# A change to a kernel

A Trainium2 kernel in raw Bass for eight cores. Each change is traced through the code before it is run; then its result is given, and at the end why.

## The inputs

From the reference program:

~~~python
kernel_name = 'mk_sandwich_d1_jaxref_2048_b9e46c'
def setup_inputs(seed: int = 0):
    np.random.seed(seed)
    _w = jnp.asarray
    def _L0_attn_setup():
        import jax, jax.numpy as jnp
        import numpy as np
        B, N, E, H = (1, 4096, 2048, 16)
        D = E // H
        DEGREE = 4
        LN_EPS = 1e-05
        ROPE_BASE = 10000.0
        def rope_cos_sin(n, d):
            inv_freq = 1.0 / ROPE_BASE ** (jnp.arange(0, d, 2, dtype=jnp.float32) / d)
            t = jnp.arange(n, dtype=jnp.float32)[:, None] * inv_freq[None, :]
            return (jnp.cos(t), jnp.sin(t))
        def apply_rope(x, cos, sin):
            x1, x2 = jnp.split(x, 2, axis=-1)
            c = cos[None, :, None, :]
            s = sin[None, :, None, :]
            return jnp.concatenate([x1 * c - x2 * s, x1 * s + x2 * c], axis=-1)
        def layernorm(x, scale, bias, eps=LN_EPS):
            m = jnp.mean(x, axis=-1, keepdims=True)
            v = jnp.var(x, axis=-1, keepdims=True)
            return (x - m) * jax.lax.rsqrt(v + eps) * scale + bias
        def polynomial_attention(q, k, v, degree, is_causal):
            a = jnp.einsum('bhnd,bhmd->bhnm', q, k) ** degree
            if is_causal:
                a = jnp.tril(a)
            denom = jnp.sum(a, axis=-1, keepdims=True)
            return jnp.einsum('bhnm,bhmd->bhnd', a / denom, v)
        key = jax.random.key(seed)
        k0, k1, k2 = jax.random.split(key, 3)
        x = jax.random.normal(k0, (B, N, E), dtype=jnp.float32)
        w_qkv = jax.random.normal(k1, (E, 3 * E), dtype=jnp.float32) * (1.0 / np.sqrt(E))
        w_out = jax.random.normal(k2, (E, E), dtype=jnp.float32) * (1.0 / np.sqrt(E))
        ln_scale = jnp.ones((D,), dtype=jnp.float32)
        ln_bias = jnp.zeros((D,), dtype=jnp.float32)
        return {'x': x, 'w_qkv': w_qkv, 'w_out': w_out, 'ln_scale': ln_scale, 'ln_bias': ln_bias}
    _L0_attn_in = _L0_attn_setup()
    def _L0_ffn_setup():
        import jax, jax.numpy as jnp
        import numpy as np
        def binarize_weight(w):
            alpha = jnp.mean(jnp.abs(w), axis=tuple(range(1, w.ndim)), keepdims=True)
            bw = jnp.where(w >= 0, 1.0, -1.0) * alpha
            return jax.lax.stop_gradient(bw - w) + w
        key = jax.random.key(seed)
        k1, k2, k3 = jax.random.split(key, 3)
        in_features, out_features = (2048, 2048)
        x = jax.random.normal(k1, (8, 2048, in_features), dtype=jnp.float32)
        std = np.sqrt(2.0 / out_features).astype(np.float32)
        weight = jax.random.normal(k2, (out_features, in_features), dtype=jnp.float32) * std
        bias = jax.random.normal(k3, (out_features,), dtype=jnp.float32) * 0.01
        return {'x': x, 'weight': weight, 'bias': bias}
    _L0_ffn_in = _L0_ffn_setup()
    _d = {
        "L0_attn_x": _L0_attn_in["x"],
        "L0_attn_w_qkv": _L0_attn_in["w_qkv"],
        "L0_attn_w_out": _L0_attn_in["w_out"],
        "L0_attn_ln_scale": _L0_attn_in["ln_scale"],
        "L0_attn_ln_bias": _L0_attn_in["ln_bias"],
        "L0_ffn_weight": _L0_ffn_in["weight"],
        "L0_ffn_bias": _L0_ffn_in["bias"],
    }
    _x0 = _d["L0_attn_x"]
    _d["L0_attn_x"] = jax.random.normal(jax.random.fold_in(jax.random.key(seed), 1), (8, 2048, 2048), dtype=_x0.dtype)
    del _x0
    return _d
~~~

## The kernel

This version passes the check below. Parts that the changes do not touch are left out, as marked.

~~~python
import contextlib
import numpy as np
import ml_dtypes
import concourse.bass as bass
import concourse.mybir as mybir
from concourse.ap import AP
from concourse.bass_utils import run_bass_kernel_spmd
F32 = mybir.dt.float32
BF16 = mybir.dt.bfloat16
FP8 = mybir.dt.float8e4
AOT = mybir.AluOpType
ACTF = mybir.ActivationFunctionType
AX = mybir.AxisListType
N = 2048
E = 2048
H = 16
D = 128
MC = 16
KC = 16
NB = 4
EPS = 1e-5
LAG = 4
BLAG = 2
def by_partition(table):
    n = table.shape[1]
    return np.ascontiguousarray(
        table.reshape(16, 128, n).transpose(1, 0, 2).reshape(128, 16 * n))
def by_head(w):
    parts = w.reshape(KC, 128, 3, H, D).transpose(3, 1, 0, 2, 4)
    return np.ascontiguousarray(parts.reshape(H, 128, KC * 384))
def host_consts():
    inv = 1.0 / (10000.0 ** (np.arange(0, D, 2, dtype=np.float32) / D))
    t = np.arange(N, dtype=np.float32)[:, None] * inv[None, :]
    cos = np.cos(t).astype(np.float32)
    sin = np.sin(t).astype(np.float32)
    return {
        "ctab": by_partition(np.concatenate([cos, cos], 1)).astype(ml_dtypes.bfloat16),
        "stab": by_partition(np.concatenate([-sin, sin], 1)).astype(ml_dtypes.bfloat16),
        "ident": np.eye(128, dtype=np.float32).astype(ml_dtypes.bfloat16),
        "tri": np.triu(np.ones((128, 128), np.float32)).astype(ml_dtypes.bfloat16),
    }
class Seen:
    def __init__(self, eng):
        self.eng = eng
        self.top = {}
    def wait_ge(self, sem, value):
        if value > self.top.get(sem.name, 0):
            self.eng.wait_ge(sem, value)
            self.top[sem.name] = value
def unit(h, i, j):
    return h * 40 + 2 * i * (i + 1) + j
def width(i, j):
    return 512 - 128 * max(0, j - 4 * i)
def squared_by_vector(h, u):
    return u % 4 != 0 if h == H - 1 else h == H - 2 and u % 2 == 1
def attention_steps(h):
    order = [(i, j) for i in range(NB) for j in range(4 * i + 4)]
    slot, place = [], 0
    for k, (i, j) in enumerate(order):
        place = max(place + (3 if j == 0 and i > 0 else 0), k + LAG)
        slot.append(place)
        place += 0 if j % 2 == 0 else 1
    done = 0
    for k in range(max(slot) + 1):
        if k < len(order):
            i, j = order[k]
            yield 0.35 + 0.65 * width(i, j) / 512, ("s", h, i, j)
        while done < len(order) and slot[done] <= k:
            i, j = order[done]
            yield 0.0, ("pv", h, i, j)
            if j == 4 * i + 1 or j == 4 * i + 3:
                yield 0.0, ("epi", h, i, (j - 4 * i) // 2)
                if j == 4 * i + 3 and (h == H - 1 or i == NB - 1):
                    yield 0.0, ("spill", h, i, 0)
            done += 1
def steps():
    for p in range(1, H + 2):
        ua = list(attention_steps(p - 2)) if p >= 2 else []
        total = sum(weight for weight, _ in ua)
        done, ia, normed = 0.0, 0, 0
        if 1 <= p <= H:
            yield ("stats", p - 1, 0, 0)
        for m in range(MC):
            if 1 <= p <= H:
                while normed < min(MC, (m + 1) * (16 / 13 if p < H else 4)):
                    yield ("norm", p - 1, normed, 0)
                    normed += 1
                if m == (12 if p < H else 3):
                    yield ("final", p - 1, 0, 0)
                if m == (15 if p < H else 8):
                    yield ("gain", p - 1, 0, 0)
            for q in range(4):
                if p < H:
                    yield ("qkv", p, m, q)
                while ia < len(ua) and done <= total * (4 * m + q + 1) / 64:
                    done += ua[ia][0]
                    yield ua[ia][1]
                    ia += 1
            if m == 1 and 1 <= p and p + 1 < H:
                yield ("wload", p + 1, 0, 0)
            if m == 2 and p == 1:
                yield ("fwload", 0, 0, 0)
            if m == 8 and 1 <= p <= H:
                yield ("fwsign", p - 1, 0, 0)
            if m == 4 and 1 <= p < H:
                yield ("fwload", p, 0, 0)
            if p == H - 1 and 1 <= m <= 11:
                yield ("wout", m - 1, 0, 0)
            if p == H + 1 and m in (4, 9):
                yield ("alpha", m // 5, 0, 0)
            if m == 14 and 1 <= p <= H:
                yield ("fwstore", p - 1, 0, 0)
        while ia < len(ua):
            yield ua[ia][1]
            ia += 1
        if p == H - 1:
            for m in range(11, MC):
                yield ("wout", m, 0, 0)
def build_nc():
    nc = bass.Bass("TRN2", target_bir_lowering=False)
    xh = nc.dram_tensor("xb", [N, E], F32, kind="ExternalInput")
    wqkv = nc.dram_tensor("wqkv", [H, 128, KC * 384], F32, kind="ExternalInput")
    wout = nc.dram_tensor("wout", [E, E], F32, kind="ExternalInput")
    gam = nc.dram_tensor("gam", [D], F32, kind="ExternalInput")
    bet = nc.dram_tensor("bet", [D], F32, kind="ExternalInput")
    fwt = nc.dram_tensor("fwt", [E, E], F32, kind="ExternalInput")
    fb = nc.dram_tensor("fb", [E], F32, kind="ExternalInput")
    ctabh = nc.dram_tensor("ctab", [128, MC * D], BF16, kind="ExternalInput")
    stabh = nc.dram_tensor("stab", [128, MC * D], BF16, kind="ExternalInput")
    identh = nc.dram_tensor("ident", [128, 128], BF16, kind="ExternalInput")
    trih = nc.dram_tensor("tri", [128, 128], BF16, kind="ExternalInput")
    out_h = nc.dram_tensor("out", [N, E], F32, kind="ExternalOutput")
    attn_h = nc.dram_tensor("attn_sc", [MC, 128, H, 128], BF16, kind="Internal")
    sgn_h = nc.dram_tensor("sgn_sc", [E, E], FP8, kind="Internal")
    with contextlib.ExitStack() as top:
        TE = top.enter_context
        def sem(name):
            return TE(nc.semaphore(name))
        LNXT = TE(nc.sbuf_tensor("LNXT", [128, KC * N], BF16))
        GAM = TE(nc.sbuf_tensor("GAM", [128, 1], F32))
        BET = TE(nc.sbuf_tensor("BET", [128, 1], F32))
        CP = TE(nc.sbuf_tensor("CP", [128, 8], F32))
        ACC = TE(nc.sbuf_tensor("ACC", [128, E], F32))
        ONE = TE(nc.sbuf_tensor("ONE", [128, 128], F32))
        CS = TE(nc.sbuf_tensor("CS", [128, 2 * MC * 128], BF16))
        CT, ST = CS[:, 0:MC * 128], CS[:, MC * 128:2 * MC * 128]
        ALPHB = CS.bitcast(F32)
        WH0 = TE(nc.sbuf_tensor("WH0", [128, KC * 384], BF16))
        AT = [WH0[:, i * N:(i + 1) * N] for i in range(3)]
        QR = TE(nc.sbuf_tensor("QR", [128, MC * 256], F32))
        BST = TE(nc.sbuf_tensor("BST", [128, 24], F32))
        OST = TE(nc.sbuf_tensor("OST", [128, 24], F32))
        BM = [TE(nc.sbuf_tensor(f"BM{i}", [128, 8], F32)) for i in range(5)]
        OM = [TE(nc.sbuf_tensor(f"OM{i}", [128, 8], F32)) for i in range(2)]
        CM = [TE(nc.sbuf_tensor(f"CM{i}", [128, 8], F32)) for i in range(2)]
        P0 = TE(nc.psum_tensor("P0", [128, 2048], F32))
        P1 = TE(nc.psum_tensor("P1", [128, 2048], F32))
        PB, PC = P0, P1
        PS = [P0[:, i * 512:(i + 1) * 512] for i in range(4)]
        PQ = [P1[:, i * 512:(i + 1) * 512] for i in range(2)]
        PV = P1[:, 1024:2048]
        C_ZERO, C_I128, C_I2048, C_EPS, C_TWO, C_ONE = 0, 1, 2, 3, 4, 5
        def cp(col):
            return CP[:, col:col + 1]
        with contextlib.ExitStack() as sA:
            TA = sA.enter_context
            TRI = TA(nc.sbuf_tensor("TRI", [128, 128], BF16))
            RINV = [TA(nc.sbuf_tensor(f"RINV{i}", [128, 16], F32)) for i in range(2)]
            IDENT = TA(nc.sbuf_tensor("IDENT", [128, 128], BF16))
            OUTH = TA(nc.sbuf_tensor("OUTH", [128, 2 * N], BF16))
            AFM = TA(nc.sbuf_tensor("AFM", [128, 2 * N], BF16))
            XB = [TA(nc.sbuf_tensor(f"XB{i}", [128, E], F32)) for i in range(2)]
            LNC = TA(nc.sbuf_tensor("LNC", [128, 2 * E], BF16))
            XST = TA(nc.sbuf_tensor("XST", [128, 24], F32))
            XM = [TA(nc.sbuf_tensor(f"XM{i}", [128, 8], F32)) for i in range(2)]
            WH = [WH0, TA(nc.sbuf_tensor("WH1", [128, KC * 384], BF16))]
            T1 = [TA(nc.sbuf_tensor(f"T1{i}", [128, 256], F32)) for i in range(2)]
            T2 = [TA(nc.sbuf_tensor(f"T2{i}", [128, 256], F32)) for i in range(2)]
            QST = TA(nc.sbuf_tensor("QST", [128, 192], F32))
            MEANS = TA(nc.sbuf_tensor("MEANS", [128, 32], F32))
            RQ = TA(nc.sbuf_tensor("RQ", [128, 32], F32))
            SMA = TA(nc.sbuf_tensor("SMA", [128, 32], F32))
            SMB = TA(nc.sbuf_tensor("SMB", [128, 32], F32))
            SMC = TA(nc.sbuf_tensor("SMC", [128, 32], F32))
            QN = TA(nc.sbuf_tensor("QN", [128, MC * 256], BF16))
            QFM = [TA(nc.sbuf_tensor(f"QFM{i}", [128, N], BF16)) for i in range(2)]
            KFM = [TA(nc.sbuf_tensor(f"KFM{i}", [128, N], BF16)) for i in range(2)]
            VPAD = [TA(nc.sbuf_tensor(f"VPAD{i}", [128, MC * 129], BF16))
                    for i in range(2)]
            S4B = [TA(nc.sbuf_tensor(f"S4B{i}", [128, 512], BF16)) for i in range(5)]
            S4B += [LNC[:, 2064 + i * 512:2064 + (i + 1) * 512] for i in range(3)]
            def vpad(h, off, n):
                if h % 3 < 2:
                    return VPAD[h % 3][:, off:off + n]
                return LNC[:, off:off + n]
            XIN = [XB[0][:], XB[1][:], QN.bitcast(F32)[:], OUTH.bitcast(F32)[:],
# ... lines 197 to 203 left out
        with contextlib.ExitStack() as sB:
            TB = sB.enter_context
            SW = TB(nc.sbuf_tensor("SW", [128, KC * E], FP8))
            X = [QR[:, 0:E], QR[:, E:2 * E]]
            X += [TB(nc.sbuf_tensor(f"X{i}", [128, E], F32)) for i in range(2, 5)]
            Y = TB(nc.sbuf_tensor("Y", [128, E], F32))
            JUNK = TB(nc.sbuf_tensor("JUNK", [128, E], BF16))
            LN2C = [TB(nc.sbuf_tensor(f"LN2C{i}", [128, E], BF16)) for i in range(2)]
            L2F = [TB(nc.sbuf_tensor(f"L2F{i}", [128, E], BF16)) for i in range(3)]
# ... lines 213 to 219 left out
        d_l2 = [sem(f"d_l2{i}") for i in range(3)]
        d_out = [sem(f"d_out{i}") for i in range(5)]
        d_ct, d_st, d_tri = sem("d_ct"), sem("d_st"), sem("d_tri")
        d_id = sem("d_id")
        d_x = [sem(f"d_x{i}") for i in range(5)]
        d_w = [sem(f"d_w{i}") for i in range(2)]
        d_qk = [sem(f"d_qk{k}") for k in range(2)]
        d_at = [sem(f"d_at{i}") for i in range(2)]
        d_as = [sem(f"d_as{i}") for i in range(2)]
        d_fw = [sem(f"d_fw{i}") for i in range(2)]
        d_fs = [sem(f"d_fs{i}") for i in range(2)]
        consts, ones = sem("consts"), sem("ones")
        xst, xag, xsd, xrc, xnm = sem("xst"), sem("xag"), sem("xsd"), sem("xrc"), sem("xnm")
        lnc, xtr, xev = sem("lnc"), sem("xtr"), sem("xev")
        pq, t1s, t2s, vp, qr = sem("pq"), sem("t1s"), sem("t2s"), sem("vp"), sem("qr")
        qst, hst, hsd, qn, qf = sem("qst"), sem("hst"), sem("hsd"), sem("qn"), sem("qf")
        ps, s2, s4, tri, pvd = sem("ps"), sem("s2"), sem("s4"), sem("tri"), sem("pvd")
        s4v, rin, oh = sem("s4v"), sem("rin"), sem("oh")
# ... lines 238 to 254 left out
        def rows_landed(c):
            return (d_ae[c], 16) if c < 3 else (d_ar[c % 3], 16 * (c // 3))
        def x_landed(c):
            if c < 2:
                return d_xe[c], 16
            return d_xr[c % 5], 16 * (c // 5 + (0 if c % 5 < 2 else 1))
        def stage_a_over(w):
            w.wait_ge(pvd, 640)
            w.wait_ge(oh, 256)
            w.wait_ge(d_qk[1], 256)
            w.wait_ge(ala, 16)
            w.wait_ge(d_as[0], 128)
            w.wait_ge(d_as[1], 176)
            w.wait_ge(d_fs[0], 128)
            w.wait_ge(d_fs[1], 128)
        def row_steps():
            for c in range(MC + BLAG):
                if c < MC:
                    yield ("proj", c)
                if c >= BLAG:
                    yield ("ffn", c - BLAG)
        def tensor_program(t):
            w = Seen(t)
            def project(h, m, b):
                par, n = h % 2, h * 16 + m
                if b == 0:
                    w.wait_ge(xev, 2 * (m + 1))
                    w.wait_ge(d_w[par], 16 * (h // 2 + 1))
                    w.wait_ge(vp, n - 1)
                for kc in range(4 * b, 4 * b + 4):
# ... lines 285 to 292 left out
            for k in range(MC + 2):
# ... lines 294 to 297 left out
                if 0 <= m < MC:
                    w.wait_ge(lnc, m + 1)
                    for half in range(2):
                        w.wait_ge(xev, 2 * (m - 1) + half + 1)
                        for kc in range(8 * half, 8 * half + 8):
                            mm = t.matmul(P0[:, kc * 128:(kc + 1) * 128],
# ... lines 304 to 307 left out
            for kind, h, a, b in steps():
                if kind == "qkv":
                    project(h, a, b)
                elif kind == "s":
                    i, j = a, b
                    par, u = h % 2, unit(h, i, j)
                    s0 = 512 - width(i, j)
                    w.wait_ge(qf, 2 * (h + 1))
                    w.wait_ge(s2, u - 3)
                    t.matmul(PS[u % 4][:, 0:512 - s0],
                             KFM[par][:, j * 128:(j + 1) * 128],
                             QFM[par][:, i * 512 + s0:(i + 1) * 512],
                             start=True, stop=True).then_inc(ps, 1)
                elif kind == "pv":
                    i, j = a, b
                    u = unit(h, i, j)
# ... lines 324 to 377 left out
        def wc_plane(kc):
            return XB0B[:, 0:E] if kc % 2 == 0 else XB1B[:, E:2 * E]
        def bits_plane(kc):
            return XB0U[:, 0:E] if kc % 2 == 0 else XB1U[:, E:2 * E]
        def sg_plane(kc):
            return XB0E[:, 2 * E + (kc % 2) * E:2 * E + (kc % 2 + 1) * E]
        def vector_program(v):
# ... lines 385 to 395 left out
            def rope(h, m):
                n, b = h * 16 + m, m % 2
                w.wait_ge(pq, n + 1)
                v.tensor_tensor(T1[b][:], PQ[b][:, 0:256],
                                AP(CS, m * 128, [[2 * MC * 128, 128], [0, 2], [1, 128]]),
                                AOT.mult).then_inc(t1s, 1)
                v.tensor_tensor(T2[b][:],
                                AP(P1, b * 512 + 64, [[2048, 128], [128, 2], [-64, 2], [1, 64]]),
                                AP(CS, (MC + m) * 128,
                                   [[2 * MC * 128, 128], [0, 2], [1, 128]]),
                                AOT.mult).then_inc(t2s, 1)
                w.wait_ge(t1s, n + 1)
                w.wait_ge(t2s, n + 1)
                v.tensor_tensor(QR[:, m * 256:(m + 1) * 256], T1[b][:], T2[b][:],
                                AOT.add).then_inc(qr, 1)
                w.wait_ge(qr, n + 1)
                w.wait_ge(hst, 7 * h)
                for k in range(2):
                    col = 2 * m + k
                    o = m * 256 + k * 128
                    v.bn_stats(QST[:, col * 6:col * 6 + 6],
                               QR[:, o:o + 128]).then_inc(qst, 1)
            for k in range(MC + 3):
                if k < MC:
# ... lines 420 to 424 left out
                if 1 <= k <= MC:
                    xm = XM[(k - 1) % 2]
                    w.wait_ge(xsd, k)
                    v.reciprocal(xm[:, 3:4], xm[:, 2:3]).then_inc(xrc, 1)
                    w.wait_ge(xrc, k)
                    v.tensor_scalar(xm[:, 4:5], xm[:, 0:1], xm[:, 3:4], -1.0, AOT.mult,
                                    AOT.mult).then_inc(xnm, 1)
                if k < MC:
                    w.wait_ge(xst, 4 * (k + 1))
# ... lines 434 to 441 left out
            w.wait_ge(xtr, 32)
            v.memset(AP(LNC, 128, [[2 * E, 128], [129, 16], [1, 1]]), 1.0).then_inc(ones, 1)
            w.wait_ge(lnc, 16)
            w.wait_ge(d_gam, 16)
            w.wait_ge(d_bet, 16)
            for kind, h, a, bb in steps():
                par = h % 2
                if kind == "qkv" and bb == 3:
                    rope(h, a)
                elif kind == "stats":
                    w.wait_ge(qst, 32 * (h + 1))
                    me, ve, mo, vo = (AP(QST, k, [[192, 128], [6, 32]]) for k in (1, 2, 4, 5))
                    v.tensor_tensor(SMA[:], me, mo, AOT.add).then_inc(hst, 1)
                    v.tensor_tensor(SMB[:], me, mo, AOT.subtract).then_inc(hst, 1)
                    v.tensor_tensor(SMC[:], ve, vo, AOT.add).then_inc(hst, 1)
                    w.wait_ge(hst, 7 * h + 2)
                    v.tensor_tensor(SMB[:], SMB[:], SMB[:], AOT.mult).then_inc(hst, 1)
                    v.tensor_scalar(MEANS[:], SMA[:], 0.5, None, AOT.mult,
                                    AOT.bypass).then_inc(hst, 1)
                    w.wait_ge(hst, 7 * h + 4)
                    v.scalar_tensor_tensor(SMC[:], SMB[:], 32.0, SMC[:], AOT.mult,
                                           AOT.add).then_inc(hst, 1)
                    w.wait_ge(hsd, h + 1)
                    v.reciprocal(RQ[:], SMB[:]).then_inc(hst, 1)
                elif kind == "norm":
                    m = a
                    w.wait_ge(hst, 7 * h + 7)
                    for k in range(2):
                        col = 2 * m + k
                        o = m * 256 + k * 128
                        w.wait_ge(d_qk[k], 16 * h)
                        v.tensor_scalar(
                            QN[:, k * N + m * 128:k * N + m * 128 + 128],
                            QR[:, o:o + 128], MEANS[:, col:col + 1], RQ[:, col:col + 1],
                            AOT.subtract, AOT.mult).then_inc(qn, 1)
                elif kind == "gain":
                    for k, fm in ((0, QFM), (1, KFM)):
                        w.wait_ge(d_qk[k], 16 * (h + 1))
                        v.tensor_scalar(fm[par][:], fm[par][:], GAM[:], BET[:], AOT.mult,
                                        AOT.add).then_inc(qf, 1)
                elif kind == "s" and squared_by_vector(h, unit(h, a, bb)):
                    u, nj = unit(h, a, bb), width(a, bb)
                    w.wait_ge(s2, u + 1)
                    w.wait_ge(pvd, u - 7)
                    v.tensor_tensor(S4B[u % 8][:, 0:nj], S2B[u % 4][:, 0:nj],
                                    S2B[u % 4][:, 0:nj], AOT.mult).then_inc(s4v, 1)
                elif kind == "epi":
                    i, half = a, bb
                    blk = i * 4 + 2 * half
                    w.wait_ge(pvd, unit(h, i, 4 * i + 2 * half + 1) + 1)
                    v.reciprocal(RINV[par][:, blk:blk + 2],
                                 AP(P1, 1024 + half * 512 + 128, [[2048, 128], [256, 2]])
                                 ).then_inc(rin, 1)
                    w.wait_ge(rin, 8 * h + 2 * i + half + 1)
                    w.wait_ge(d_at[par], 16 * (h // 2))
                    for sub in range(2 * half, 2 * half + 2):
                        o = par * N + (i * 4 + sub) * 128
                        v.tensor_scalar(OUTH[:, o:o + 128],
                                        PV[:, 256 * sub:256 * sub + 128],
                                        RINV[par][:, i * 4 + sub:i * 4 + sub + 1], None,
                                        AOT.mult, AOT.bypass).then_inc(oh, 1)
                elif kind == "fwsign":
                    kc = h
# ... lines 505 to 513 left out
                    w.wait_ge(ala, kc)
                    v.tensor_tensor(ACC[:], wpl, ACC[:], AOT.add).then_inc(ala, 1)
                elif kind == "alpha":
                    w.wait_ge(pal, h + 1)
# ... lines 518 to 521 left out
            for kind, c in row_steps():
                if kind == "proj":
# ... lines 524 to 532 left out
                    w.wait_ge(bsd, c + 1)
                    v.reciprocal(bm[:, 3:4], bm[:, 2:3]).then_inc(brc, 1)
                    w.wait_ge(brc, c + 1)
                    w.wait_ge(*x_landed(c))
                    v.scalar_tensor_tensor(x[:], PB[:], bm[:, 3:4], x[:], AOT.mult,
                                           AOT.add).then_inc(o1, 1)
                    v.tensor_scalar(bm[:, 4:5], bm[:, 0:1], bm[:, 3:4], -1.0, AOT.mult,
                                    AOT.mult).then_inc(bnm, 1)
                    w.wait_ge(o1, c + 1)
                    w.wait_ge(oag, c)
# ... lines 543 to 547 left out
                    w.wait_ge(osd, c + 1)
                    v.reciprocal(om[:, 3:4], om[:, 2:3]).then_inc(orc, 1)
                    w.wait_ge(orc, c + 1)
                    stage_a_over(w)
                    w.wait_ge(d_l2[(c - 2) % 3], 16 * ((c - 2) // 3 + 1))
                    v.tensor_scalar(LN2C[c % 2][:], x[:], om[:, 0:1], om[:, 3:4],
                                    AOT.subtract, AOT.mult).then_inc(l2c, 1)
                else:
                    bm, cm, x = BM[c % 5], CM[c % 2], X[c % 5]
                    w.wait_ge(d_bias, 16)
                    for nb in range(4):
                        w.wait_ge(pc, 4 * c + nb + 1)
                        w.wait_ge(fin, c)
                        v.tensor_tensor(Y[:, nb * 512:(nb + 1) * 512],
                                        PC[:, nb * 512:(nb + 1) * 512],
                                        ALPHB[:, nb * 512:(nb + 1) * 512],
                                        AOT.mult).then_inc(mul, 1)
                    w.wait_ge(mul, 4 * (c + 1))
                    v.scalar_tensor_tensor(Y[:], Y[:], 0.0, ACC[:], AOT.add, AOT.add,
# ... lines 567 to 571 left out
                    v.tensor_tensor(cm[:, 5:6], cm[:, 4:5], cm[:, 4:5],
                                    AOT.mult).then_inc(cst, 1)
                    w.wait_ge(cst, 6 * c + 2)
                    w.wait_ge(ysq, c + 1)
                    v.scalar_tensor_tensor(cm[:, 2:3], cm[:, 1:2], 1.0 / 2048.0, cm[:, 5:6],
                                           AOT.mult, AOT.subtract).then_inc(cst, 1)
                    w.wait_ge(csd, c + 1)
                    v.reciprocal(cm[:, 3:4], cm[:, 6:7]).then_inc(cst, 1)
                    w.wait_ge(cst, 6 * c + 4)
                    v.tensor_scalar(cm[:, 5:6], cm[:, 4:5], cm[:, 3:4], -1.0, AOT.mult,
                                    AOT.mult).then_inc(cst, 1)
                    w.wait_ge(cst, 6 * c + 5)
                    w.wait_ge(bnm, c + 1)
                    v.tensor_tensor(cm[:, 7:8], cm[:, 5:6], bm[:, 4:5],
                                    AOT.add).then_inc(cst, 1)
                    w.wait_ge(xsh, c + 1)
                    v.scalar_tensor_tensor(x[:], Y[:], cm[:, 3:4], x[:], AOT.mult,
                                           AOT.add).then_inc(fin, 1)
        def scalar_program(s):
            w = Seen(s)
            w.wait_ge(consts, 6)
            def values(h, m):
                w.wait_ge(t2s, h * 16 + m + 1)
                w.wait_ge(pvd, 40 * (h - 2))
                s.activation(vpad(h, m * 129, 128), PQ[m % 2][:, 256:384],
                             ACTF.Identity).then_inc(vp, 1)
            for k in range(MC + 3):
                if 2 <= k < MC + 2:
                    for half in range(2):
                        w.wait_ge(xtr, 2 * (k - 2) + half + 1)
                        o = (k - 2) * E + half * 1024
                        s.activation(LNXT[:, o:o + 1024],
                                     P0[:, half * 1024:(half + 1) * 1024],
                                     ACTF.Identity).then_inc(xev, 1)
                if 1 <= k <= MC:
                    m = k - 1
                    w.wait_ge(xnm, m + 1)
                    w.wait_ge(xtr, 2 * (m - 1))
                    s.activation(LNC[:, (m % 2) * E:(m % 2 + 1) * E], XIN[m % 5],
                                 ACTF.Identity, bias=XM[m % 2][:, 4:5],
                                 scale=XM[m % 2][:, 3:4]).then_inc(lnc, 1)
                if k < MC:
                    xm = XM[k % 2]
                    w.wait_ge(xag, k + 1)
                    s.activation(xm[:, 2:3], xm[:, 1:2], ACTF.Sqrt,
                                 bias=cp(C_EPS)).then_inc(xsd, 1)
                if k >= 3:
                    values(0, k - 3)
            for kind, h, a, bb in steps():
                if kind == "qkv" and bb == 3:
                    values(h, a)
                elif kind == "stats":
                    w.wait_ge(hst, 7 * h + 6)
                    s.activation(SMB[:], SMC[:], ACTF.Sqrt, bias=cp(C_EPS),
                                 scale=1.0 / 128.0).then_inc(hsd, 1)
                elif kind == "s":
                    i, j = a, bb
                    u, nj = unit(h, i, j), width(i, j)
                    w.wait_ge(ps, u + 1)
                    if u >= 4:
                        w.wait_ge(*s4_at[u - 4])
                    s.activation(S2B[u % 4][:, 0:nj], PS[u % 4][:, 0:nj],
                                 ACTF.Square).then_inc(s2, 1)
                    if not squared_by_vector(h, u):
                        w.wait_ge(s2, u + 1)
                        w.wait_ge(pvd, u - 7)
                        s.activation(S4B[u % 8][:, 0:nj], S2B[u % 4][:, 0:nj],
                                     ACTF.Square).then_inc(s4, 1)
            for kind, c in row_steps():
                if kind == "proj":
                    bm, om = BM[c % 5], OM[c % 2]
                    w.wait_ge(bag, c + 1)
                    s.activation(bm[:, 2:3], bm[:, 1:2], ACTF.Sqrt,
                                 bias=cp(C_EPS)).then_inc(bsd, 1)
                    w.wait_ge(oag, c + 1)
                    s.activation(om[:, 2:3], om[:, 1:2], ACTF.Sqrt,
                                 bias=cp(C_EPS)).then_inc(osd, 1)
                else:
                    cm, x = CM[c % 2], X[c % 5]
# ... lines 651 to 656 left out
                    s.activation(cm[:, 6:7], cm[:, 2:3], ACTF.Sqrt,
                                 bias=cp(C_EPS)).then_inc(csd, 1)
                    w.wait_ge(cst, 6 * c + 6)
                    s.activation(x[:], x[:], ACTF.Identity,
                                 bias=cm[:, 7:8]).then_inc(xsh, 1)
        def gpsimd_program(g):
            w = Seen(g)
            def wload(h):
                w.wait_ge(pq, 16 * (h - 1))
                g.dma_start(out=WH[h % 2][:], in_=wqkv[h, :, :]).then_inc(d_w[h % 2], 16)
# ... lines 667 to 677 left out
            for kind, h, a, b in steps():
                if kind == "wload":
                    wload(h)
                elif kind == "s" and b - 4 * a >= 0:
# ... lines 682 to 684 left out
                    g.tensor_tensor(S4B[u % 8][:, 0:128], S4B[u % 8][:, 0:128], TRI[:],
                                    AOT.mult).then_inc(tri, 1)
                elif kind == "fwload":
                    kc = h
                    w.wait_ge(lnc, 16)
                    w.wait_ge(ala, kc - 1)
                    g.dma_start(out=wc_plane(kc),
                                in_=fwt[kc * 128:(kc + 1) * 128, :]
                                ).then_inc(d_fw[kc % 2], 16)
                elif kind == "fwstore":
                    kc = h
                    w.wait_ge(sg, kc + 1)
                    g.dma_start(out=sgn_h[kc * 128:(kc + 1) * 128, :],
                                in_=sg_plane(kc)).then_inc(d_fs[kc % 2], 16)
                elif kind == "wout":
                    w.wait_ge(pq, 240 + h + 1)
                    if h >= 11:
                        w.wait_ge(d_qk[1], 240)
                    g.dma_start(out=LNXT[:, h * E:(h + 1) * E],
                                in_=wout[h * 128:(h + 1) * 128, :]).then_inc(d_wo, 16)
            stage_a_over(w)
            g.dma_start(out=X[2][:], in_=xh[256:384, :]).then_inc(d_xr[2], 16)
            g.dma_start(out=AP(SW, 0, [[KC * E, 128], [E, 16], [1, E]]),
                        in_=AP(sgn_h, 0, [[E, 128], [E * 128, 16], [1, E]])
                        ).then_inc(d_sw, 16)
            for c in (3, 4):
                g.dma_start(out=X[c][:], in_=xh[c * 128:(c + 1) * 128, :]
                            ).then_inc(d_xr[c], 16)
            w.wait_ge(pal, 2)
            g.dma_start(out=ACC[:], in_=AP(fb, 0, [[0, 128], [1, E]])).then_inc(d_bias, 16)
            for kind, c in row_steps():
                if kind == "proj":
# ... lines 717 to 730 left out
            for k in range(5):
                w.wait_ge(d_out[k], 16 * len(range(k, MC, 5)))
        def sync_program(y):
            w = Seen(y)
            for c in range(MC):
                w.wait_ge(lnc, c - 4)
                y.dma_start(out=XIN[c % 5], in_=xh[c * 128:(c + 1) * 128, :]
                            ).then_inc(d_x[c % 5], 16)
            for kind, h, a, b in steps():
                par = h % 2
                if kind == "final":
                    w.wait_ge(qn, 32 * (h + 1))
                    w.wait_ge(ps, 40 * (h - 1))
                    for k, fm in ((0, QFM), (1, KFM)):
                        y.dma_start_transpose(
                            AP(fm[par], 0, [[N, 128], [128, 16], [1, 128]]),
                            QN[:, k * N:(k + 1) * N]).then_inc(d_qk[k], 16)
                elif kind == "spill":
                    first, blocks = (4 * a, 4) if h == H - 1 else (0, MC)
                    turn = h // 2 + (a if h == H - 1 else 0)
                    place = par * N + first * 128
                    w.wait_ge(oh, 16 * h + first + blocks)
                    w.wait_ge(d_as[par], 16 * (h // 2))
                    y.dma_start_transpose(
                        AP(AFM, place, [[2 * N, 128], [128, blocks], [1, 128]]),
                        AP(OUTH, place, [[2 * N, 128], [128, blocks], [1, 128]])
                    ).then_inc(d_at[par], 16)
                    w.wait_ge(d_at[par], 16 * (turn + 1))
                    y.dma_start(out=AP(attn_h, first * 128 * H * 128 + h * 128,
                                       [[H * 128, 128], [128 * H * 128, blocks], [1, 128]]),
                                in_=AP(AFM, place, [[2 * N, 128], [128, blocks], [1, 128]])
                                ).then_inc(d_as[par], 16)
                    if h == H - 1 and a == 1:
                        w.wait_ge(qn, 512)
                        for c in range(2):
                            y.dma_start(out=X[c][:], in_=xh[c * 128:(c + 1) * 128, :]
# ... lines 767 to 783 left out
        block = TE(nc.Block())
        @block.tensor
        def _(t):
            tensor_program(t)
        @block.vector
        def _(v):
            vector_program(v)
        @block.scalar
        def _(s):
            scalar_program(s)
        @block.gpsimd
        def _(g):
            gpsimd_program(g)
        @block.sync
        def _(y):
            sync_program(y)
    return nc
_CACHE = {}
# ... lines 802 to 808 left out
    base = {
        "wqkv": by_head(np.asarray(L0_attn_w_qkv, np.float32)),
        "wout": np.ascontiguousarray(np.asarray(L0_attn_w_out, np.float32)),
        "gam": np.ascontiguousarray(np.asarray(L0_attn_ln_scale, np.float32)),
        "bet": np.ascontiguousarray(np.asarray(L0_attn_ln_bias, np.float32)),
        "fwt": np.ascontiguousarray(np.asarray(L0_ffn_weight, np.float32).T),
# ... lines 815 to 823 left out
~~~

## The check

Each version is built for the chip and then run in the instruction-level simulator with its race detector on. The run must end, and the outputs must be finite and agree with the reference within bounds. A version can fail by a data race, a semaphore race, a deadlock, NaN or inf, wrong values, a read of memory that it has not written, or a refusal by the build. The simulator fills memory that was never written with NaN and refuses most reads of bytes that still belong to an earlier tile.

## Change 1, to the kernel above

~~~diff
--- before.py
+++ after.py
@@ -52,7 +52,8 @@
 def width(i, j):
     return 512 - 128 * max(0, j - 4 * i)
 def squared_by_vector(h, u):
-    return u % 4 != 0 if h == H - 1 else h == H - 2 and u % 2 == 1
+    k = u % 40
+    return h == H - 1 and (k % 2 == 1 if k < 12 else k % 4 != 0)
 def attention_steps(h):
     order = [(i, j) for i in range(NB) for j in range(4 * i + 4)]
     slot, place = [], 0
@@ -73,49 +74,78 @@
                 if j == 4 * i + 3 and (h == H - 1 or i == NB - 1):
                     yield 0.0, ("spill", h, i, 0)
             done += 1
+def progress(g):
+    return (g - 25) * 7 / 106 if g < 131 else (g - 19) / 16
+def normal_steps(p, m):
+    late = p - 1
+    if p == 1:
+        plan = {0: [("stats", 0, 0), ("norm", 0, 0, 4)], 1: [("norm", 0, 4, 8)],
+                2: [("final", 0, 0)], 3: [("stats", 0, 1), ("norm", 0, 8, 12)],
+                4: [("norm", 0, 12, 16)], 5: [("final", 0, 1)], 6: [("gain", 0, 0)],
+                8: [("gain", 0, 1)]}
+    elif p < H:
+        plan = {0: [("stats", late, 1)], 1: [("gain", late, 0), ("norm", late, 8, 10)],
+                2: [("norm", late, 10, 12)], 3: [("norm", late, 12, 14)],
+                4: [("norm", late, 14, 16)], 5: [("final", late, 1)], 7: [("gain", late, 1)]}
+    else:
+        plan = {0: [("gain", late, 0), ("stats", late, 1), ("norm", late, 8, 12)],
+                1: [("norm", late, 12, 16), ("final", late, 1)], 7: [("gain", late, 1)]}
+    if p < H:
+        for k, place in enumerate((8, 9, 10, 11, 12, 13, 14)):
+            first, end = min(8, 2 * k - 2), min(8, 2 * k)
+            if k == 0:
+                plan[place] = plan.get(place, []) + [("stats", p, 0)]
+            elif first < end:
+                plan[place] = [("norm", p, first, end)]
+            elif place == 14:
+                plan[place] = [("final", p, 0)]
+    for one in plan.get(m, []):
+        if one[0] == "norm":
+            for block in range(one[2], one[3]):
+                yield ("norm", one[1], block, 0)
+        else:
+            yield one + (0,)
 def steps():
-    for p in range(1, H + 2):
-        ua = list(attention_steps(p - 2)) if p >= 2 else []
-        total = sum(weight for weight, _ in ua)
-        done, ia, normed = 0.0, 0, 0
-        if 1 <= p <= H:
-            yield ("stats", p - 1, 0, 0)
-        for m in range(MC):
-            if 1 <= p <= H:
-                while normed < min(MC, (m + 1) * (16 / 13 if p < H else 4)):
-                    yield ("norm", p - 1, normed, 0)
-                    normed += 1
-                if m == (12 if p < H else 3):
-                    yield ("final", p - 1, 0, 0)
-                if m == (15 if p < H else 8):
-                    yield ("gain", p - 1, 0, 0)
+    stream = []
+    for h in range(H):
+        one = list(attention_steps(h))
+        total = sum(weight for weight, _ in one)
+        stream += [(weight / total, step) for weight, step in one]
+    done, at = 0.0, 0
+    yield ("fwload", 0, 0, 0)
+    yield ("fwload", 1, 0, 0)
+    for p in range(1, H + 1):
+        for m in range(MC if p < H else MC + 4):
+            yield from normal_steps(p, m)
             for q in range(4):
                 if p < H:
                     yield ("qkv", p, m, q)
-                while ia < len(ua) and done <= total * (4 * m + q + 1) / 64:
-                    done += ua[ia][0]
-                    yield ua[ia][1]
-                    ia += 1
-            if m == 1 and 1 <= p and p + 1 < H:
+                while at < len(stream) and done < progress(16 * p + m + (q + 1) / 4) - 1e-6:
+                    done += stream[at][0]
+                    yield stream[at][1]
+                    at += 1
+            if m == 1 and p + 1 < H:
                 yield ("wload", p + 1, 0, 0)
-            if m == 2 and p == 1:
-                yield ("fwload", 0, 0, 0)
-            if m == 8 and 1 <= p <= H:
-                yield ("fwsign", p - 1, 0, 0)
-            if m == 4 and 1 <= p < H:
-                yield ("fwload", p, 0, 0)
+            if m == 6 and p == 1:
+                yield ("fwsign", 0, 0, 0)
+                yield ("fwstore", 0, 0, 0)
+            if p < H:
+                if m == 4 and p + 1 < H:
+                    yield ("fwload", p + 1, 0, 0)
+                if m == 14:
+                    yield ("fwsign", p, 0, 0)
+                if m == 15:
+                    yield ("fwstore", p, 0, 0)
             if p == H - 1 and 1 <= m <= 11:
                 yield ("wout", m - 1, 0, 0)
-            if p == H + 1 and m in (4, 9):
+            if p == H and m == 8:
+                for kc in range(11, KC):
+                    yield ("wout", kc, 0, 0)
+            if p == H and m in (4, 9):
                 yield ("alpha", m // 5, 0, 0)
-            if m == 14 and 1 <= p <= H:
-                yield ("fwstore", p - 1, 0, 0)
-        while ia < len(ua):
-            yield ua[ia][1]
-            ia += 1
-        if p == H - 1:
-            for m in range(11, MC):
-                yield ("wout", m, 0, 0)
+    while at < len(stream):
+        yield stream[at][1]
+        at += 1
 def build_nc():
     nc = bass.Bass("TRN2", target_bir_lowering=False)
     xh = nc.dram_tensor("xb", [N, E], F32, kind="ExternalInput")
@@ -261,7 +291,7 @@
         def stage_a_over(w):
             w.wait_ge(pvd, 640)
             w.wait_ge(oh, 256)
-            w.wait_ge(d_qk[1], 256)
+            w.wait_ge(d_qk[1], 512)
             w.wait_ge(ala, 16)
             w.wait_ge(d_as[0], 128)
             w.wait_ge(d_as[1], 176)
@@ -312,7 +342,7 @@
                     i, j = a, b
                     par, u = h % 2, unit(h, i, j)
                     s0 = 512 - width(i, j)
-                    w.wait_ge(qf, 2 * (h + 1))
+                    w.wait_ge(qf, 4 * h + (2 if i < 2 else 4))
                     w.wait_ge(s2, u - 3)
                     t.matmul(PS[u % 4][:, 0:512 - s0],
                              KFM[par][:, j * 128:(j + 1) * 128],
@@ -409,7 +439,7 @@
                 v.tensor_tensor(QR[:, m * 256:(m + 1) * 256], T1[b][:], T2[b][:],
                                 AOT.add).then_inc(qr, 1)
                 w.wait_ge(qr, n + 1)
-                w.wait_ge(hst, 7 * h)
+                w.wait_ge(hst, 7 * (2 * h - 1 + m // 8))
                 for k in range(2):
                     col = 2 * m + k
                     o = m * 256 + k * 128
@@ -449,35 +479,39 @@
                 if kind == "qkv" and bb == 3:
                     rope(h, a)
                 elif kind == "stats":
-                    w.wait_ge(qst, 32 * (h + 1))
-                    me, ve, mo, vo = (AP(QST, k, [[192, 128], [6, 32]]) for k in (1, 2, 4, 5))
-                    v.tensor_tensor(SMA[:], me, mo, AOT.add).then_inc(hst, 1)
-                    v.tensor_tensor(SMB[:], me, mo, AOT.subtract).then_inc(hst, 1)
-                    v.tensor_tensor(SMC[:], ve, vo, AOT.add).then_inc(hst, 1)
-                    w.wait_ge(hst, 7 * h + 2)
-                    v.tensor_tensor(SMB[:], SMB[:], SMB[:], AOT.mult).then_inc(hst, 1)
-                    v.tensor_scalar(MEANS[:], SMA[:], 0.5, None, AOT.mult,
+                    base, cols = 7 * (2 * h + a), slice(16 * a, 16 * a + 16)
+                    w.wait_ge(qst, 32 * h + 16 * (a + 1))
+                    me, ve, mo, vo = (AP(QST, 96 * a + k, [[192, 128], [6, 16]])
+                                      for k in (1, 2, 4, 5))
+                    v.tensor_tensor(SMA[:, cols], me, mo, AOT.add).then_inc(hst, 1)
+                    v.tensor_tensor(SMB[:, cols], me, mo, AOT.subtract).then_inc(hst, 1)
+                    v.tensor_tensor(SMC[:, cols], ve, vo, AOT.add).then_inc(hst, 1)
+                    w.wait_ge(hst, base + 2)
+                    v.tensor_tensor(SMB[:, cols], SMB[:, cols], SMB[:, cols],
+                                    AOT.mult).then_inc(hst, 1)
+                    v.tensor_scalar(MEANS[:, cols], SMA[:, cols], 0.5, None, AOT.mult,
                                     AOT.bypass).then_inc(hst, 1)
-                    w.wait_ge(hst, 7 * h + 4)
-                    v.scalar_tensor_tensor(SMC[:], SMB[:], 32.0, SMC[:], AOT.mult,
-                                           AOT.add).then_inc(hst, 1)
-                    w.wait_ge(hsd, h + 1)
-                    v.reciprocal(RQ[:], SMB[:]).then_inc(hst, 1)
+                    w.wait_ge(hst, base + 4)
+                    v.scalar_tensor_tensor(SMC[:, cols], SMB[:, cols], 32.0, SMC[:, cols],
+                                           AOT.mult, AOT.add).then_inc(hst, 1)
+                    w.wait_ge(hsd, 2 * h + a + 1)
+                    v.reciprocal(RQ[:, cols], SMB[:, cols]).then_inc(hst, 1)
                 elif kind == "norm":
-                    m = a
-                    w.wait_ge(hst, 7 * h + 7)
+                    m, half = a, a // 8
+                    w.wait_ge(hst, 7 * (2 * h + half + 1))
                     for k in range(2):
                         col = 2 * m + k
                         o = m * 256 + k * 128
-                        w.wait_ge(d_qk[k], 16 * h)
+                        w.wait_ge(d_qk[k], 16 * (2 * h + half - 1))
                         v.tensor_scalar(
                             QN[:, k * N + m * 128:k * N + m * 128 + 128],
                             QR[:, o:o + 128], MEANS[:, col:col + 1], RQ[:, col:col + 1],
                             AOT.subtract, AOT.mult).then_inc(qn, 1)
                 elif kind == "gain":
                     for k, fm in ((0, QFM), (1, KFM)):
-                        w.wait_ge(d_qk[k], 16 * (h + 1))
-                        v.tensor_scalar(fm[par][:], fm[par][:], GAM[:], BET[:], AOT.mult,
+                        w.wait_ge(d_qk[k], 16 * (2 * h + a + 1))
+                        part = fm[par][:, a * 1024:(a + 1) * 1024]
+                        v.tensor_scalar(part, part, GAM[:], BET[:], AOT.mult,
                                         AOT.add).then_inc(qf, 1)
                 elif kind == "s" and squared_by_vector(h, unit(h, a, bb)):
                     u, nj = unit(h, a, bb), width(a, bb)
@@ -621,9 +655,9 @@
                 if kind == "qkv" and bb == 3:
                     values(h, a)
                 elif kind == "stats":
-                    w.wait_ge(hst, 7 * h + 6)
-                    s.activation(SMB[:], SMC[:], ACTF.Sqrt, bias=cp(C_EPS),
-                                 scale=1.0 / 128.0).then_inc(hsd, 1)
+                    w.wait_ge(hst, 7 * (2 * h + a) + 6)
+                    s.activation(SMB[:, 16 * a:16 * a + 16], SMC[:, 16 * a:16 * a + 16],
+                                 ACTF.Sqrt, bias=cp(C_EPS), scale=1.0 / 128.0).then_inc(hsd, 1)
                 elif kind == "s":
                     i, j = a, bb
                     u, nj = unit(h, i, j), width(i, j)
@@ -699,7 +733,7 @@
                 elif kind == "wout":
                     w.wait_ge(pq, 240 + h + 1)
                     if h >= 11:
-                        w.wait_ge(d_qk[1], 240)
+                        w.wait_ge(d_qk[1], 512)
                     g.dma_start(out=LNXT[:, h * E:(h + 1) * E],
                                 in_=wout[h * 128:(h + 1) * 128, :]).then_inc(d_wo, 16)
             stage_a_over(w)
@@ -739,12 +773,13 @@
             for kind, h, a, b in steps():
                 par = h % 2
                 if kind == "final":
-                    w.wait_ge(qn, 32 * (h + 1))
+                    w.wait_ge(qn, 32 * h + 16 * (a + 1))
                     w.wait_ge(ps, 40 * (h - 1))
                     for k, fm in ((0, QFM), (1, KFM)):
+                        o = k * N + a * 1024
                         y.dma_start_transpose(
-                            AP(fm[par], 0, [[N, 128], [128, 16], [1, 128]]),
-                            QN[:, k * N:(k + 1) * N]).then_inc(d_qk[k], 16)
+                            AP(fm[par], a * 1024, [[N, 128], [128, 8], [1, 128]]),
+                            QN[:, o:o + 1024]).then_inc(d_qk[k], 16)
                 elif kind == "spill":
                     first, blocks = (4 * a, 4) if h == H - 1 else (0, MC)
                     turn = h // 2 + (a if h == H - 1 else 0)
~~~

### Trace

1. Hunks in order.
   - `squared_by_vector`: units of head 15 only; decides whether `s4` or `s4v` is incremented.
   - `progress`, `normal_steps`, `steps`: one attention stream over all heads; stats, norm, final and gain become halves; fwload, fwsign, fwstore, wout and alpha move.
   - `stage_a_over`: `d_qk[1]` 512.
   - Scores: `qf` threshold by `i < 2`.
   - `rope`: `hst` threshold by `m // 8`.
   - Vector stats, norm, gain: 16-column halves of SMA/SMB/SMC/MEANS/RQ, halves of QN and fm.
   - Scalar stats: the same halves, `hsd` twice per head.
   - wout: `d_qk[1]` 512.
   - final: two 1024-column transposes per half, on `d_qk[0]` and `d_qk[1]`.
   Lines are left out in parts of several programs, `s4_at` and parts of fwsign and alpha among them; nothing below rests on them.

2. Does the stream start each head after its data exists? `progress` reaches 0 at g = 25 (p=1, m=9), 7 at g = 131 (p=8, m=3), then gains one head per 16. Head 0's gains are placed at p=1, m=6 and m=8, before its first score. Head 7 starts at p=8, m=3, with gain(7,0) at m=1. A head weighs 24 + 4 × 3.025 = 36.1, and i<2 weighs 10.05, or 0.278. The i=2 scores therefore come about 4.45 slots later, near m=7.45, after gain(7,1) opens m=7. At p=16 the loop runs to m=19, where progress is (276-19)/16 > 16. No cycle appears.

3. The score wait `4 * h + (2 if i < 2 else 4)`: gains run (0,0), (0,1), (1,0)..., two `qf` increments each. For i=1 the columns are 512..1023 of QFM and j ≤ 7 keeps KFM below 1024, so the first half suffices. For h=15, i=2 it asks 64, the total. This closes.

4. `rope` and QST. For h=1, m=0 the wait is 7, the whole of stats(0,0), which reads QST columns 0..95. For h=1, m=8 it is 14, stats(0,1), emitted at p=1, m=3. For h=15, m=8 it is 210, stats(14,1), emitted at p=15, m=0. Each is earlier on the vector engine, so the wait can be met.

5. Stats halves. `base` = 7(2h+a) and each call makes seven increments: SMA, SMB, SMC, square, MEANS, SMC, RQ. Scalar waits base+6, and `hsd` 2h+a+1 matches the order (0,0), (0,1), (1,0). `AP(QST, 96 * a + k, [[192, 128], [6, 16]])` ends at 96+5+90 = 191, inside the row. The slices keep one partition start and one fp32 dtype, so the operands stay legal.

6. QR reuse. norm(h,8..15) lies at p=h+1, m=1..4, before rope(h+1,8) on the same engine; norm(h,0..7) lies at p=h, m=9..12, before rope(h+1,0). At p=1, norm(0,0..3) precedes rope(1,0), and norm(0,4..7) precedes rope(1,1). The old values are read before they are replaced.

7. QN reuse. norm waits `d_qk[k], 16 * (2 * h + half - 1)`. For h=1, half 0 that is 16; for h=1, half 1 it is 32; for h=15, half 1 it is 480. Each numbers the previous final of that half. By count this is right, provided increments arrive in that order.

8. Can two finals be in flight on one `d_qk[k]`? For a middle head the vector order is gain(h,0), norm(h,8..15): the p<H plan has `1: [("gain", late, 0), ("norm", late, 8, 10)]`. gain(h,0) waits `16 * (2 * h + 1)` on both semaphores, and final(h,1) waits `qn` 32h+32, which needs those norms. So final(h,0) has landed before final(h,1) is issued. For p=16 the plan also puts gain(15,0) before norm(15,8..15). final(h+1,0) follows gain(h,1) at m=7 through its norms. These heads close.

9. Head 0 uses a different plan: norm(0,0..7), `2: [("final", 0, 0)]`, `3: [("stats", 0, 1), ("norm", 0, 8, 12)]`, `4: [("norm", 0, 12, 16)]`, `5: [("final", 0, 1)]`, and only then `6: [("gain", 0, 0)]`. norm(0,8) waits 16 × (0+1-1) = 0, which `Seen` skips. Sync issues final(0,0) after `qn` ≥ 16, then final(0,1) after `qn` ≥ 32 and `ps` ≥ -40. stats(0,1) waits `qst`, `hst` and `hsd`; rope waits `pq`, `t1s`, `t2s`, `qr`, `hst`. No printed wait of these depends on `d_qk`, and no fm reader runs until gain(0,0).

10. Thus both halves can be in flight, each adding 16 to `d_qk[0]`, and likewise `d_qk[1]`. Then gain(0,0) waits `16 * (2 * h + a + 1)` = 16. Does the single sync queue order them? The Trainium skill's DMA page states that completion is not FIFO per issuing engine, and that two DMAs in flight sharing one semaphore let a wait for the first be filled by the second's increments. So `d_qk[0] >= 16` can be met by final(0,1) or by a mixture. gain(0,0) would then touch QFM[0][:, 0:1024] while its transpose still writes. Before the change, the next final on a semaphore came only after norms that had waited for all earlier counts.

11. The other shared semaphores. fwload 0 and 1 use `d_fw[0]` and `d_fw[1]`; fwload(2) waits `ala` ≥ 1, placed after fwsign(0). Both initial loads wait `lnc` 16, so XB0 and XB1 have been consumed. fwload(2), at p=1 m=4, blocks gpsimd until fwsign(0) at m=6 on vector, which needs no later gpsimd step that is printed.

12. final's overwrite of fm: `ps` ≥ 40(h-1) covers head h-2, which used the same parity. The destination starts at a × 1024 with eight blocks of 128, ending at 2047. Totals are 16 heads × 2 × 16 = 512, as `stage_a_over` and wout ask. final(15,1) lies at p=16, m=1, before the wouts at m=8. Values of head h wait `pvd` 40(h-2), which frees the third buffer back.

13. Vector squares of head 15 wait `pvd` u-7. The pv step of u-8 is emitted before s(u), since a slot lags by at most about seven; scalar used the same bound.

14. Weighing: thresholds, indices and stream order close everywhere else. The one open place is head 0, where gain(0,0)'s wait for 16 is not tied to final(0,0) alone. It is an ordering fault present in the program whatever the timing. The values could come out right on a typical run, but a detector following orderings should report the semaphore first, with the data race on QFM/KFM as its consequence. What remains uncertain is whether the simulator treats DMAs of one queue as completing in order. The forecast is a semaphore race on `d_qk`.

Verdict before the run: it fails with a semaphore race (chance of passing: 31 in 100).

### Result

The version failed with a semaphore race.

~~~text
SemaphoreRace: DVE (I-11855) waits for semaphore $137 d_qk0 >= 16, which can be met by SP (I-22105) (incremented it to 16) and also by SP (I-22108) (incremented it to 32): on hardware the wait may pass after either.
~~~

## Trying a fix

Step 10 found it: DVE I-11855 is gain(0,0)'s wait for `d_qk0` 16, SP I-22105 is final(0,0)'s Q transpose, and SP I-22108 is final(0,1)'s, reaching 32. Each transpose needs its semaphore's previous one landed; waiting at issue covers `d_qk[0]` and `d_qk[1]` for every head.

~~~diff
--- before.py
+++ after.py
@@ -778,4 +778,5 @@
                     for k, fm in ((0, QFM), (1, KFM)):
                         o = k * N + a * 1024
+                        w.wait_ge(d_qk[k], 16 * (2 * h + a))
                         y.dma_start_transpose(
                             AP(fm[par], a * 1024, [[N, 128], [128, 8], [1, 128]]),
~~~

final(0,1) now waits for 16 on each semaphore, so its increments follow those that gain(0,0) counts. Later finals wait for 16 × (2h + a), exactly the total already issued, so no cycle can form. The halves stay split. The remaining risk is a second fault in the moved feed-forward or alpha steps, whose bodies are partly left out; the printed thresholds and placements close. Chance of passing: 85 in 100.

The patched version passed the check.

The pass confirms that no second fault was hidden on this check; the patched version was not run on a chip. The wait cures the fault. It gives up the overlap of head 0's two transposes on each semaphore, and sync's later steps wait behind it. From head 1 on, the gains and norms already implied the same order. The split into halves stays, and the printed code shows no other place to mend.

## Why change 1 failed

The deciding rule is on the Trainium skill's DMA page: completion is not FIFO per issuing engine, and increments of two in-flight DMAs on one semaphore can mix. An increment that a wait does not count is safe once it is ordered after the wait, or after the increments that the wait counts. In the failing version, final(0,1)'s increment was ordered after neither.

The original kernel issued one final per head; the next head's norms waited `16 * h` before allowing the next final. On a chip, gain(0,0) could scale a half still being written (not run).

The trace in hindsight. The forecast was right. Steps 9 and 10 decided it, and they hold.

The result settles step 14's doubt for this wait: the check does not take the increments of these two DMAs of one queue on one semaphore as landing in order. The data race on QFM and KFM that step 14 expected as a consequence was not reported; the patched version removes its cause. The same pattern on `d_qk[1]` is not named by the message and gets the same wait.

Step 11 rested partly on left-out lines of fwsign, and steps 12 and 13 use `pvd`, whose increments are not printed, so step 1's claim that nothing below rests on left-out lines is false. Step 11's words "placed after fwsign(0)" do not fit fwload(2), which `steps` yields at m=4, before fwsign(0) at m=6, as the same step says later.

To carry over. When a change lets a second DMA raise a semaphore on which some wait counts only the first, as a split into halves does, check every schedule branch, the first round's special plan included, that the second DMA is issued after that wait or after the first DMA's full count. Otherwise move the issue behind the wait, add a wait at the issue, or give each DMA its own semaphore.
